# A change to a kernel

A Trainium2 kernel in raw Bass. Each change is traced through the code before it is run; then its result is given, and at the end why.

## The inputs

From the reference program:

~~~python
kernel_name = 'mk_xattn_seq_d1_seqx_r4_64a91f'
~~~

The reference program's inputs, by name, type and shape:

~~~text
x: float32 [16, 112, 320]
ctx_2048: float32 [16, 375, 512]
fside_S_0: float32 [112]
L0_xattn_W_q: float32 [320, 320]
L0_xattn_W_k: float32 [512, 320]
L0_xattn_W_v: float32 [512, 320]
L0_xattn_W_k_ip: float32 [512, 320]
L0_xattn_W_v_ip: float32 [512, 320]
L0_xattn_W_out: float32 [320, 320]
L0_xattn_b_out: float32 [320]
~~~

## The kernel

This version passes the check below. Parts that the changes do not touch are left out, as marked.

~~~python
import concourse.bass as bass
from concourse import mybir
from concourse.alu_op_type import AluOpType as ALU
from contextlib import ExitStack
F32 = mybir.dt.float32
F16 = mybir.dt.float16
ACT = mybir.ActivationFunctionType
AX = mybir.AxisListType
B, S, C = 16, 112, 320
T, E = 375, 512
NIP = 4
TX = T - NIP
H = 20
DH = C // H
P = 128
# ... lines 16 to 22 stand in the diff
HH = H // 2
VW = DH + 1 + NIP
OW = HH * 2 * VW
EPS = 1e-12
SEM_SCALE = 0.5
W_UP = 64.0
G_DOWN = 1.0 / 64.0
Q_SCALE = DH ** -0.5
NM = 10
PIECE_Q, PIECES_K, PIECES_V, PIECES_G = 0, (1, 2, 3), (5, 7, 9), (4, 6, 8)
# ... lines 33 to 37 left out
MAKE_STEP = {0: (0, 0, 2), **{2 * k - 1 + half: (k, half, half + 1) for k in range(1, NM) for half in range(2)}}
TAKE_STEP = {2 * k + 1: k for k in range(NM)}
NX = EC + 1
PIECES_TEXT, PIECE_X = tuple(range(EC)), EC
SPLIT_STEP = {2: 0, 4: 1, 6: 2, 8: 3, 10: 4}
POOL_PIECES = (2, 3, PIECE_X)
DVE_PIECES = tuple(k for k in range(NX) if k not in POOL_PIECES)
# ... lines 45 to 52 stand in the diff
SOFT = len(SOFT_AT)
# ... lines 54 to 61 stand in the diff
    return START_ORDER.index(k) if a.n == 0 else k
def channels(j):
    return P if j < CC - 1 else CR
class Batch:
    def __init__(self, n, odd, pair):
        self.n, self.odd, self.pair = n, odd, pair
    def next(self):
        return Batch(self.n + 1, 1 - self.odd, self.pair + self.odd)
    def last(self):
        return Batch(self.n - 1, 1 - self.odd, self.pair - (1 - self.odd))
def build(nc, x, x_t, ctx_t, ip, ip_t, mask, w_q, w_k, w_v, w_k_ip, w_v_ip, w_out, b_out, out):
    scratch = nc.dram_tensor("v_ip_scratch", (B * NIP, C), F32, kind="Internal").ap()
    stack = ExitStack()
    with stack:
        def sb(name, shape, dt=F32):
            return stack.enter_context(nc.sbuf_tensor(name, shape, dt))
        def ps(name, shape):
            return stack.enter_context(nc.psum_tensor(name, shape, F32))
        def sem(name):
            return stack.enter_context(nc.semaphore(name))
        ident = sb("ident", [P, P])
        ident_16 = sb("ident_16", [P, P], F16)
# ... lines 84 to 117 left out
        k_hi = sb("k_hi", [P, CC, T], F16)
        k_lo = sb("k_lo", [P, CC, T], F16)
        q_hi = sb("q_hi", [P, CC, 2, S_PAD], F16)
        q_lo = sb("q_lo", [P, CC, 2, S_PAD], F16)
        k_st = [sb(f"k_st{i}", [P, NG, T], F16) for i in range(2)]
        q_st = [sb(f"q_st{i}", [P, NG, 2, S_PAD], F16) for i in range(2)]
        gram_hi = [sb(f"gram_hi{i}", [TC, NT, TX], F16) for i in range(2)]
        gram_lo = [sb(f"gram_lo{i}", [TC, NT, TX], F16) for i in range(2)]
        gram_2hi = sb("gram_2hi", [TC, 2, TX], F16)
# ... lines 127 to 135 stand in the diff
        half_sb = [sb(f"half_sb{i}", [S, 2, OW]) for i in range(2)]
        ip_score = [sb(f"ip_score{i}", [S, H, NIP]) for i in range(2)]
        vals = sb("vals", [S, H, VW])
        rsum = sb("rsum", [S, H])
# ... lines 140 to 151 left out
        ps_pT = ps("ps_pT", [P, 512])
        ps_gram = [ps(f"ps_gram{i}", [P, 512]) for i in range(2)]
        ps_val = ps("ps_val", [P, 512])
        ps_prep = [ps(f"ps_prep{i}", [P, 512]) for i in range(2)]
        s_w = [sem(f"s_w{i}") for i in range(4)]
        s_wq, s_wo, s_ip = sem("s_wq"), sem("s_wo"), sem("s_ip")
        s_small = sem("s_small")
        s_ctx, s_x = sem("s_ctx"), [sem(f"s_x{i}") for i in range(2)]
        s_xt = [sem(f"s_xt{i}") for i in range(2)]
        s_ctx0 = [sem(f"s_ctx0_{e}") for e in range(EC)]
        s_vip_out, s_vip_in = sem("s_vip_out"), sem("s_vip_in")
        s_kst = [sem(f"s_kst{i}") for i in range(2)]
        s_qst = [sem(f"s_qst{i}") for i in range(2)]
        s_store = sem("s_store")
        s_zero, s_const, s_qmask, s_wsplit_hi, s_wsplit_lo = (sem(n) for n in ("s_zero", "s_const", "s_qmask", "s_wsplit_hi", "s_wsplit_lo"))
        s_wk_last = sem("s_wk_last")
        s_pool_set, s_fill, s_ipsq, s_ipdiag = sem("s_pool_set"), sem("s_fill"), sem("s_ipsq"), sem("s_ipdiag")
        s_setup_pe, s_setup_ev = sem("s_setup_pe"), sem("s_setup_ev")
        s_prep, s_prep_hi, s_prep_lo, s_part_lo = sem("s_prep"), sem("s_prep_hi"), sem("s_prep_lo"), sem("s_part_lo")
        s_split_hi, s_split_lo, s_split_pool = sem("s_split_hi"), sem("s_split_lo"), sem("s_split_pool")
# ... lines 172 to 179 stand in the diff
        s_fin_exp, s_attn_hi = sem("s_fin_exp"), sem("s_attn_hi")
        s_text_out, s_fin, s_fin_ev = sem("s_text_out"), sem("s_fin"), sem("s_fin_ev")
        SETUP_BANKS = (ps_prep[0], ps_gram[0], ps_gram[1])
        block = stack.enter_context(nc.Block())
        def reached(eng, s, value):
            if not (isinstance(value, int) and value <= 0):
                eng.wait_ge(s, value)
# ... lines 187 to 190 left out
        def load_rows(eng, dst, src, s):
            eng.dma_start(dst[:, 0:CC - 1, 0:C], src[0:(CC - 1) * P, :].rearrange("(c p) n -> p c n", p=P)).then_inc(s, 16)
            eng.dma_start(dst[0:CR, CC - 1, 0:C], src[(CC - 1) * P:C, :]).then_inc(s, 16)
# ... lines 194 to 198 left out
        def q_restack(odd, terms):
            return restack(q_st[odd], (q_hi, q_hi, q_lo, q_lo), terms)
        def k_restack(odd, terms):
            return restack(k_st[odd], (k_hi, k_lo, k_hi, k_lo), terms)
        @block.sync
        def _(sp):
            def load_ctx(a):
                sp.wait_ge(s_split_hi, NX * (a.n - 1) + PIECES_TEXT[-1] + 1)
                sp.wait_ge(s_split_lo, len(DVE_PIECES) * a.n)
                sp.wait_ge(s_split_pool, len(POOL_PIECES) * a.n - 1)
                sp.dma_start(ctx_sb[:, :, :], ctx_t[a.n, :, :].rearrange("(c p) t -> p c t", p=P)).then_inc(s_ctx, 16)
            def load_xt(a):
                reached(sp, s_split_hi, NX * (a.n - 1))
                reached(sp, s_split_pool, len(POOL_PIECES) * (a.n - 1))
                sp.dma_start(xt_sb[a.odd][:, 0:CC - 1, :], x_t[a.n, 0:(CC - 1) * P, :].rearrange("(c p) s -> p c s", p=P)).then_inc(s_xt[a.odd], 16)
                sp.dma_start(xt_sb[a.odd][0:CR, CC - 1, :], x_t[a.n, (CC - 1) * P:C, :]).then_inc(s_xt[a.odd], 16)
# ... lines 215 to 237 stand in the diff
                sp.dma_start(ctx_sb[:, e, :], ctx_t[0, e * P:(e + 1) * P, :]).then_inc(s_ctx0[e], 16)
            sp.wait_ge(s_zero, 1)
            load_xt(Batch(0, 0, 0))
            sp.dma_start(ip_rows[:, :], ip[:, :]).then_inc(s_ip, 16)
            sp.dma_start(ip_T[:, :, :], ip_t.rearrange("(c p) n -> p c n", p=P)).then_inc(s_ip, 16)
            load_context_weight(sp, 2)
            load_context_weight(sp, 1)
            load_xt(Batch(1, 1, 0))
            load_ctx(Batch(1, 1, 0))
            load_context_weight(sp, 3)
            sp.dma_start(bias_sb[:, :], b_out.partition_broadcast(S)).then_inc(s_small, 16)
            sp.dma_start(mask_sb[:, :], mask.rearrange("(s a) -> s a", a=1)).then_inc(s_small, 16)
            sp.wait_ge(s_const, 3)
            stack_q(Batch(0, 0, 0), (0, 1))
# ... lines 252 to 267 stand in the diff
            for x_ in xt_sb:
                nc.gpsimd.memset(x_[:, CC - 1, :], 0.0)
            nc.gpsimd.memset(wq_sb[:, 0:CC - 1, C:CC * P], 0.0)
# ... lines 271 to 273 left out
            nc.gpsimd.memset(ident[:, :], 0.0)
# ... lines 275 to 283 left out
            for t_ in (*text_hi, *text_lo):
                nc.gpsimd.memset(t_[:, :, T:T_PAD], 0.0)
            for t_ in (q_hi, q_lo, pT_hi, pT_lo):
                nc.gpsimd.memset(t_[:, :, :, S:S_PAD], 0.0)
            for t_ in (kip_hi, kip_lo):
                nc.gpsimd.memset(t_[:, CC - 1, :, :], 0.0)
            nc.gpsimd.memset(ident_16[:, :], 0.0).then_inc(s_fill, 1)
            pool.wait_ge(s_fill, 3)
            nc.gpsimd.affine_select(out=ident_16[:, :], in_=ident_16[:, :], compare_op=ALU.not_equal, fill=1.0,
                                    base=0, pattern=[[-1, P]], channel_multiplier=1).then_inc(s_const, 1)
# ... lines 294 to 300 stand in the diff
            nc.gpsimd.memset(vip_diag[:, :, :], 0.0).then_inc(s_pool_set, 1)
            def residual(a):
                pool.wait_ge(s_x[a.odd], 16 * (a.pair + 1))
                reached(pool, s_fin_ev, NF * (a.n - 1))
                nc.gpsimd.tensor_tensor(x_bias[a.odd][:, :], x_sb[a.odd][:, :], bias_sb[:, :], ALU.add).then_inc(s_xbias, 1)
            def batch_k_ip(a):
                reached(pool, s_kst[1 - a.odd], 256 * (a.last().pair + 1))
                for k_, ip in ((k_hi, kip_hi), (k_lo, kip_lo)):
                    last = nc.gpsimd.tensor_copy(k_[:, :, TX:T], ip[:, :, :, bass.ds(a.n, 1)].rearrange("p c n a -> p c (n a)"))
                last.then_inc(s_kip, 1)
# ... lines 311 to 313 left out
            pool.wait_ge(s_pool_set, 1)
            nc.gpsimd.tensor_tensor(ip_norm[:, 2:3], ip_norm[:, 1:2], minus_half[0:B * NIP, 0:1], ALU.pow).then_inc(s_pool_set, 1)
            pool.wait_ge(s_small, 32)
            def split_lo(a, k):
                pool.wait_ge(s_split_hi, NX * a.n + k + 1)
                if k in PIECES_TEXT:
                    hi, lo = (t[a.odd][:, k, 0:T] for t in (text_hi, text_lo))
                    last = nc.gpsimd.tensor_tensor(lo, ctx_sb[:, k, :], hi, ALU.subtract)
# ... lines 322 to 332 stand in the diff
                return nc.gpsimd.tensor_tensor(vals[:, half * HH:(half + 1) * HH, :], o[:, :, 0:VW], o[:, :, VW:2 * VW], ALU.add)
            def inverse_roots(part):
# ... lines 335 to 371 stand in the diff
                        residual(b)
                    if turning and SPLIT_STEP.get(h - 4) in POOL_PIECES:
# ... lines 374 to 380 stand in the diff
            def split3(dst, parts_l, parts_r, chunks, part=None):
                n, total = 0, 3 * chunks
                for c in range(chunks):
                    for a, b_ in ((0, 0), (0, 1), (1, 0)):
                        if part is None or c in part:
                            last = nc.tensor.matmul(dst, parts_l(a, c), parts_r(b_, c), start=(n == 0), stop=(n == total - 1))
# ... lines 387 to 389 left out
            def make(a, k, banks=ps_prep, half0=0, half1=2, at=0):
                bank = banks[place(a, k) % len(banks)]
                text = (text_hi[a.odd], text_lo[a.odd])
                part = range(half0 * EC // 2, half1 * EC // 2)
# ... lines 394 to 400 left out
                if k == PIECE_TURN_G and half0 == 0:
                    pe.wait_ge(s_prep_hi, NM * a.n + place(a, PIECES_G[1]) + 1)
# ... lines 403 to 420 left out
                elif k in PIECES_G:
                    i = PIECES_G.index(k)
                    m, n0 = TROWS[i], i * TC
                    hi, lo = text
# ... lines 425 to 445 left out
            def scores(b, h):
# ... lines 447 to 450 left out
                reached(pe, s_prob, g - 1)
                reached(pe, s_ip_score, g - 1)
                nc.tensor.matmul(ps_score[h % 2][:, 0:T], q_st[b.odd][:, h // 2, h % 2, :], k_st[b.odd][:, h // 2, :],
# ... lines 454 to 499 stand in the diff
                reached(pe, s_fin_ev, NF * f.n + k)
                if k == 0:
                    pe.wait_ge(s_soft, SOFT * (f.n + 1))
                    last = nc.tensor.transpose(bank[0:H * NIP, 0:S], fprob[:, :, :].rearrange("s h n -> s (h n)"), ident[0:S, 0:S])
                elif k == 1:
                    pe.wait_ge(s_vip_in, 16 * H)
                    last = nc.tensor.matmul(bank[0:S, 0:C], fprob_T[:, :], vip_diag[:, f.n, :] if isinstance(f.n, int)
# ... lines 507 to 547 left out
            pe.wait_ge(s_prep_lo, NM)
            pe.wait_ge(s_setup_ev, 4)
            def body(b, prepare, turning, finishing):
                finish_step = FINISH_STEP if prepare else LAST_FINISH_STEP
                for h in range(H):
# ... lines 553 to 558 left out
                    elif prepare:
                        transposes(b.next(), 0)
                    if finishing and h in finish_step:
                        finish(b.last(), finish_step[h], NM * (b.n + 1) + (h // 2 if prepare else 0))
                    products(b, h)
                    if prepare and h in MAKE_STEP:
# ... lines 565 to 570 stand in the diff
        @block.scalar
        def _(act):
            def split_hi(a, k, first=False):
                if k in PIECES_TEXT:
                    if first:
                        act.wait_ge(s_ctx0[k], 16)
                    elif k == 0:
# ... lines 578 to 586 left out
            def make_hi(a, k, banks=ps_prep):
                bank = banks[place(a, k) % len(banks)]
                act.wait_ge(s_prep, NM * a.n + place(a, k) + 1)
# ... lines 590 to 600 left out
                elif k in PIECES_G:
# ... lines 602 to 610 left out
                    last = nc.scalar.activation(val[a.odd][0:m, i, :, DH + 1:VW],
                                                bank[0:m, TX - n0:T - n0].unsqueeze(1).to_broadcast([m, H, NIP]), ACT.Copy, scale=G_DOWN)
                else:
                    i = PIECES_V.index(k)
                    m = TROWS[i]
                    last = nc.scalar.activation(val[a.odd][0:m, i, :, 0:DH], bank[0:m, 0:C].rearrange("p (h d) -> p h d", d=DH),
                                                ACT.Copy, scale=1.0 / W_UP)
                last.then_inc(s_prep_hi, 1)
            def exps(b, h):
# ... lines 620 to 640 stand in the diff
                    reached(act, s_text_out, b.n - 1)
                    reached(act, s_soft, SOFT * (b.n - 2) + SOFT_ARGS)
                nc.scalar.activation(half_sb[b.odd][:, half, :], ps_val[0:S, 0:OW], ACT.Copy).then_inc(s_half, 1)
            def fin_exp(f):
                act.wait_ge(s_soft, SOFT * f.n + SOFT_ARGS)
                reached(act, s_soft, SOFT * f.n)
                nc.scalar.activation(fexp[:, :, :], fused[:, :, :], ACT.Exp).then_inc(s_fin_exp, 1)
            def attn_out(f):
                act.wait_ge(s_fin, NF * f.n + 3)
                nc.scalar.activation(attn_hi[:, :, :].rearrange("p c s -> p (c s)"), ps_prep[1][:, 0:CC * S], ACT.Copy).then_inc(s_attn_hi, 1)
# ... lines 651 to 657 left out
            def split_weight(hi, raw, s, loads):
                act.wait_ge(s, 16 * loads)
                nc.scalar.activation(hi, raw, ACT.Copy, scale=W_UP).then_inc(s_wsplit_hi, 1)
# ... lines 661 to 665 left out
            nc.scalar.activation(wk_last[:, :, 0, :], w_raw[:, :, 0, C - CR:C], ACT.Copy, scale=W_UP).then_inc(s_wk_last, 1)
# ... lines 667 to 672 left out
            act.wait_ge(s_prep_hi, place(start, PIECES_K[-1]) + 1)
            act.wait_ge(s_kip, 1)
            for dst, src in k_restack(0, (0, 2)):
                act.dma_start(dst, src).then_inc(s_kst[0], 16)
            make_hi(start, PIECES_V[0], SETUP_BANKS)
            for k in range(NX):
                split_hi(Batch(1, 1, 0), k)
# ... lines 680 to 696 stand in the diff
                        split_hi(b.next().next(), SPLIT_STEP[h])
                    if finishing and (FINISH_STEP if prepare else LAST_FINISH_STEP).get(h) == 2:
                        attn_out(b.last())
                    if h + 3 < H:
# ... lines 701 to 717 stand in the diff
                act.wait_ge(s_store, 16 * B)
            all_batches(body, tail)
        @block.vector
        def _(dve):
            def low_part(out_, psum, scale, hi):
                return nc.vector.scalar_tensor_tensor(out=out_, in0=psum, scalar=scale, in1=hi, op0=ALU.mult, op1=ALU.subtract)
            def add_part(io, psum, scale):
                return nc.vector.scalar_tensor_tensor(out=io, in0=psum, scalar=scale, in1=io, op0=ALU.mult, op1=ALU.add)
            def split_lo(a, k):
                dve.wait_ge(s_split_hi, NX * a.n + k + 1)
                if k in PIECES_TEXT:
                    hi, lo = (t[a.odd][:, k, 0:T] for t in (text_hi, text_lo))
# ... lines 730 to 733 left out
            def make_lo(a, k, banks=ps_prep):
                bank = banks[place(a, k) % len(banks)]
                dve.wait_ge(s_prep_hi, NM * a.n + place(a, k) + 1)
# ... lines 737 to 751 left out
                elif k in PIECES_G:
# ... lines 753 to 756 left out
                    g, gl, v = gram_hi[a.odd], gram_lo[a.odd], val[a.odd]
                    low_part(gl[0:m, i, n0:n0 + m], bank[0:m, 0:m], G_DOWN, g[0:m, i, n0:n0 + m]).then_inc(s_part_lo, 1)
# ... lines 759 to 767 left out
                else:
                    i = PIECES_V.index(k)
                    m = TROWS[i]
                    last = low_part(val[a.odd][0:m, i, :, VW:VW + DH], bank[0:m, 0:C].rearrange("p (h d) -> p h d", d=DH),
                                    1.0 / W_UP, val[a.odd][0:m, i, :, 0:DH])
                last.then_inc(s_prep_lo, 1)
            def minimum(b, h):
                g = H * b.n + h
# ... lines 776 to 786 stand in the diff
                dve.wait_ge(s_dual, g + 1)
                nc.vector.tensor_tensor_reduce(out=quad_junk[:, h % 2, :], in0=ps_gram[h % 2][0:S, 0:TX], in1=dual[:, h % 2, :], scale=1.0,
                                               scalar=0.0, op0=ALU.mult, op1=ALU.add,
                                               accum_out=quad[b.odd][:, h:h + 1]).then_inc(s_quad, 1)
            def norms(f, k, h0, h1):
                r, n = rsum[:, h0:h1], nrm[:, :, h0:h1]
                if k == 0:
                    return nc.vector.reciprocal(r, vals[:, h0:h1, DH])
                if k == 1:
# ... lines 796 to 809 stand in the diff
                if k:
                    reached(dve, s_soft, SOFT * f.n + k)
                if k < SOFT_NORMS:
                    if k == 0:
# ... lines 814 to 822 stand in the diff
                    last = pair(fused[:, :, :], vals[:, :, DH + 1:VW], over_ip(nrm[:, 0, :]), ALU.mult)
                elif k == 6:
                    inv = ip_inv[:, :, bass.ds(f.n, 1)].rearrange("s n b -> s b n").to_broadcast([S, H, NIP])
                    last = pair(fused[:, :, :], fused[:, :, :], inv, ALU.mult)
                elif k == 7:
                    dve.wait_ge(s_ip_score, H * (f.n + 1))
                    last = pair(fused[:, :, :], fused[:, :, :], ip_score[f.odd][:, :, :], ALU.subtract)
                elif k == 8:
                    last = reduce(fmax[:, 0, :], fused[:, :, :], AX.X, ALU.max)
                elif k == 9:
                    last = pair(fused[:, :, :], fused[:, :, :], over_ip(fmax[:, 0, :]), ALU.subtract)
                elif k == 10:
                    dve.wait_ge(s_fin_exp, f.n + 1)
                    last = reduce(fmax[:, 1, :], fexp[:, :, :], AX.X, ALU.add)
                elif k == 11:
                    last = v.reciprocal(fmax[:, 2, :], fmax[:, 1, :])
                else:
                    reached(dve, s_fin, NF * f.n)
                    last = v.scalar_tensor_tensor(out=fprob[:, :, :], in0=fexp[:, :, :], scalar=mask_sb[:, 0:1], in1=over_ip(fmax[:, 2, :]),
                                                  op0=ALU.mult, op1=ALU.mult)
                last.then_inc(s_soft, 1)
            def finish(f, k):
# ... lines 845 to 848 left out
                elif k == 1:
                    dve.wait_ge(s_text_out, f.n + 1)
                    last = nc.vector.tensor_tensor(attn[:, 0:C], bank[0:S, 0:C], text_out[:, :], ALU.add)
                elif k == 2:
                    dve.wait_ge(s_attn_hi, f.n + 1)
                    hi, lo = (t[:, :, :].rearrange("p c s -> p (c s)") for t in (attn_hi, attn_lo))
# ... lines 855 to 864 left out
            nc.vector.tensor_scalar(q_mask[:, :], q_mask[:, :], -Q_SCALE / W_UP, None, ALU.mult).then_inc(s_qmask, 1)
            for k in range(NX):
                split_lo(start, k)
            def split_weight(n, lo, raw, hi):
                dve.wait_ge(s_wsplit_hi, n + 1)
                low_part(lo, raw, W_UP, hi).then_inc(s_wsplit_lo, 1)
            def copy_q(pieces):
                for dst, src in pieces:
                    nc.vector.tensor_copy(dst, src).then_inc(s_qst[0], 16)
# ... lines 874 to 879 left out
            dve.wait_ge(s_prep_lo, place(start, PIECE_Q) + 1)
# ... lines 881 to 898 left out
            dve.wait_ge(s_prep_lo, place(start, PIECES_K[-1]) + 1)
            dve.wait_ge(s_kip, 1)
            for dst, src in k_restack(0, (3,)):
                nc.vector.tensor_copy(dst, src).then_inc(s_kst[0], 16)
            dve.wait_ge(s_ip, 32)
            nc.vector.tensor_tensor_reduce(out=ip_sq[:, :], in0=ip_rows[:, :], in1=ip_rows[:, :], scale=1.0, scalar=0.0,
                                           op0=ALU.mult, op1=ALU.add, accum_out=ip_norm[:, 0:1]).then_inc(s_chain, 1)
            dve.wait_ge(s_chain, 2)
            nc.vector.tensor_scalar(ip_norm[:, 1:2], ip_norm[:, 0:1], EPS * EPS, None, ALU.max).then_inc(s_ipsq, 1)
            make_lo(start, PIECES_V[0], SETUP_BANKS)
            dve.wait_ge(s_pool_set, 2)
            nc.vector.tensor_scalar(ip_norm[:, 3:4], ip_norm[:, 2:3], SEM_SCALE / G_DOWN, None, ALU.mult).then_inc(s_chain, 1)
            dve.wait_ge(s_chain, 3)
            nc.vector.tensor_scalar(ip_diag[:, :], ident[0:64, 0:64], ip_norm[:, 3:4], None, ALU.mult).then_inc(s_ipdiag, 1)
            for k in range(NX):
                split_lo(Batch(1, 1, 0), k)
            make_lo(start, PIECES_V[1], SETUP_BANKS)
            minimum(start, 0)
            minimum(start, 1)
            dve.wait_ge(s_setup_pe, 2)
            nc.vector.tensor_copy(ip_inv[:, :, :].rearrange("s n b -> s (n b)"), ps_prep[1][0:S, 0:64]).then_inc(s_setup_ev, 1)
# ... lines 920 to 926 stand in the diff
            def body(b, prepare, turning, finishing):
                later = 0 if prepare else SOFT_LATER
                finish_step = FINISH_STEP if prepare else LAST_FINISH_STEP
                def softly(h, place):
                    if finishing and (h - later, place) in SOFT_AT:
                        soft(b.last(), SOFT_AT[h - later, place])
                for h in range(H):
                    if h + 3 < H:
                        minimum(b, h + 3)
                    elif prepare:
# ... lines 937 to 945 stand in the diff
                        finish(b.last(), finish_step[h])
                    softly(h, 1)
                    quadratic(b, h)
# ... lines 949 to 959 stand in the diff
_INS = ['fside_S_0', 'L0_xattn_W_q', 'L0_xattn_W_k', 'L0_xattn_W_v', 'L0_xattn_W_k_ip', 'L0_xattn_W_v_ip',
        'L0_xattn_W_out', 'L0_xattn_b_out']
def kernel(**inputs):
# ... lines 963 to 979 left out
~~~

## The check

Each version is built for the chip and then run in the instruction-level simulator with its race detector on. The run must end, and the outputs must be finite and agree with the reference within bounds. A version can fail by a data race, a semaphore race, a deadlock, NaN or inf, wrong values, a read of memory that it has not written, or a refusal by the build. The simulator fills memory that was never written with NaN and refuses most reads of bytes that still belong to an earlier tile.

## Change 1, to the kernel above

~~~diff
--- before.py
+++ after.py
@@ -16,7 +16,7 @@
 EC = E // P
 CC = (C + P - 1) // P
 CR = C - (CC - 1) * P
-TC = T // 3
+TC = P
 NT = 3
 TROWS = [min(TC, TX - i * TC) for i in range(NT)]
 NG = C // 32
@@ -45,8 +45,11 @@
 NF = 4
 FINISH_STEP = {12: 0, 14: 1, 16: 2, 18: 3}
 LAST_FINISH_STEP = {13: 0, 15: 1, 17: 2, 19: 3}
-VALS_STEP, POW_STEPS, EXP_STEP = 0, (3, 4, 5, 6), 9
-SOFT_AT = {(2, 0): 0, (2, 1): 1, (2, 2): 2, (3, 0): 3,
+HI_SLOTS = LO_SLOTS = 4
+VAL_LATER = 2
+AHEAD_VALS_STEP, AHEAD_NORM_STEPS, AHEAD_POW_STEPS = 13, (14, 15, 16, 17), (18, 19)
+VALS_STEP, POW_STEPS, EXP_STEP = 2, (5, 6), 9
+SOFT_AT = {(3, 1): 0, (3, 2): 1, (4, 0): 2, (4, 1): 3,
            (7, 2): 4, (8, 0): 5, (8, 1): 6, (8, 2): 7, (9, 0): 8, (9, 1): 9,
            (10, 1): 10, (10, 2): 11, (11, 0): 12}
 SOFT_LATER = 1
@@ -54,8 +57,11 @@
 SOFT_NORMS, SOFT_ARGS = 4, 10
 TEXT_OUT_STEP = 8
 K_IP_STEP, RESIDUAL_STEP = 1, 11
-POW_HEADS = H // len(POW_STEPS)
-AHEAD_VALS_STEP, AHEAD_NORM_STEPS, AHEAD_POW_STEPS = 14, (15, 16, 17, 18), (18, 19)
+POWS = len(AHEAD_POW_STEPS) + len(POW_STEPS)
+POW_HEADS = H // POWS
+AHEAD = 1 + SOFT_NORMS
+Q_STACK_STEP, K_STACK_STEP, LOAD_X_STEP = 2, 8, 17
+VIP_AT = {(0, 1): 2, (0, 16): 3, (0, 17): 3, (0, 18): 3, (0, 19): 3, (1, 0): 1, (1, 1): 3, (1, 7): 1, (1, 9): 1}
 S_PAD = P
 T_PAD = NT * P
 def place(a, k):
@@ -127,9 +133,10 @@
         val = [sb(f"val{i}", [TC, NT, H, 2 * VW], F16) for i in range(2)]
         low = sb("low", [S, 4])
         prob = sb("prob", [S, 4, T])
-        pT_hi = sb("pT_hi", [TC, 2, NT, S_PAD], F16)
-        pT_lo = sb("pT_lo", [TC, 2, NT, S_PAD], F16)
-        prob_16 = sb("prob_16", [S, 2, TX], F16)
+        prob_hi = sb("prob_hi", [S, HI_SLOTS, T_PAD], F16)
+        prob_lo = sb("prob_lo", [S, LO_SLOTS, T_PAD], F16)
+        pT_hi = sb("pT_hi", [TC, HI_SLOTS, NT, S_PAD], F16)
+        pT_lo = sb("pT_lo", [TC, LO_SLOTS, NT, S_PAD], F16)
         dual = sb("dual", [S, 2, TX])
         quad_junk = sb("quad_junk", [S, 2, TX])
         quad = [sb(f"quad{i}", [S, H]) for i in range(2)]
@@ -172,8 +179,9 @@
         s_xbias, s_kip = sem("s_xbias"), sem("s_kip")
         s_score, s_low, s_prob = sem("s_score"), sem("s_low"), sem("s_prob")
         s_ip_score = sem("s_ip_score")
-        s_pT, s_pT_hi, s_pT_lo = sem("s_pT"), sem("s_pT_hi"), sem("s_pT_lo")
-        s_prob_16, s_dual = sem("s_prob_16"), sem("s_dual")
+        s_prob_hi, s_prob_lo, s_dual = sem("s_prob_hi"), sem("s_prob_lo"), sem("s_dual")
+        s_pT, s_pT_hi = sem("s_pT"), sem("s_pT_hi")
+        s_pT_lo = [sem(f"s_pT_lo{i}") for i in range(LO_SLOTS)]
         s_gram, s_val, s_quad, s_half = sem("s_gram"), sem("s_val"), sem("s_quad"), sem("s_half")
         s_ahead = sem("s_ahead")
         s_vals, s_chain, s_soft, s_rn = sem("s_vals"), sem("s_chain"), sem("s_soft"), sem("s_rn")
@@ -215,23 +223,32 @@
             def load_x(a):
                 reached(sp, s_xbias, a.n - 1)
                 sp.dma_start(x_sb[a.odd][:, :], x[a.n, :, :]).then_inc(s_x[a.odd], 16)
-            def stack_q(a, terms=range(4)):
-                reached(sp, s_score, H * (a.n - 1))
-                sp.wait_ge(s_prep_lo, NM * a.n + place(a, PIECE_Q) + 1)
-                for dst, src in q_restack(a.odd, terms):
+            def stack_q(a, terms=range(4), part=slice(0, 16)):
+                if part.start == 0:
+                    reached(sp, s_score, H * (a.n - 1))
+                    sp.wait_ge(s_prep_lo, NM * a.n + place(a, PIECE_Q) + 1)
+                for dst, src in q_restack(a.odd, terms)[part]:
                     sp.dma_start(dst, src).then_inc(s_qst[a.odd], 16)
-            def stack_k(a, terms=range(4)):
-                sp.wait_ge(s_prep_lo, NM * a.n + place(a, PIECES_K[-1]) + 1)
-                sp.wait_ge(s_kip, a.n + 1)
-                for dst, src in k_restack(a.odd, terms):
+            def stack_k(a, terms=range(4), part=slice(0, 16)):
+                if part.start == 0:
+                    sp.wait_ge(s_prep_lo, NM * a.n + place(a, PIECES_K[-1]) + 1)
+                    sp.wait_ge(s_kip, a.n + 1)
+                for dst, src in k_restack(a.odd, terms)[part]:
                     sp.dma_start(dst, src).then_inc(s_kst[a.odd], 16)
-            def spread_v_ip():
+            def turn_lo(b, h):
+                g = H * b.n + h
+                sp.wait_ge(s_prob_lo, g + 1)
+                reached(sp, s_val, g + 1 - LO_SLOTS)
+                sp.dma_start_transpose(pT_lo[:, h % LO_SLOTS, :, 0:S], prob_lo[:, h % LO_SLOTS, :]).then_inc(s_pT_lo[h % LO_SLOTS], 16)
+            def bring_v_ip():
                 sp.wait_ge(s_setup_ev, 4)
                 sp.dma_start(scratch[:, :], vip_rows[:, :]).then_inc(s_vip_out, 16)
-                sp.wait_ge(s_vip_out, 16)
-                sp.wait_ge(s_pool_set, 1)
+            def spread_v_ip(h0, h1):
+                if h0 == 0:
+                    sp.wait_ge(s_vip_out, 16)
+                    sp.wait_ge(s_pool_set, 1)
                 vip_view = scratch.rearrange("(n b) c -> n b c", n=NIP)
-                for h in range(H):
+                for h in range(h0, h1):
                     sp.dma_start(vip_diag[h * NIP:(h + 1) * NIP, :, h * DH:(h + 1) * DH],
                                  vip_view[:, :, h * DH:(h + 1) * DH]).then_inc(s_vip_in, 16)
             for e in range(EC):
@@ -252,16 +269,28 @@
             stack_k(Batch(0, 0, 0), (1,))
             load_rows(sp, wo_sb, w_out, s_wo)
             load_x(Batch(0, 0, 0))
+            for h in range(2):
+                turn_lo(Batch(0, 0, 0), h)
             def body(b, prepare, turning, finishing):
-                if turning:
-                    load_ctx(b.next().next())
-                    load_xt(b.next().next())
-                if isinstance(b.n, int) and b.n == 0:
-                    spread_v_ip()
-                if prepare:
-                    stack_q(b.next())
-                    stack_k(b.next())
-                    load_x(b.next())
+                for h in range(H):
+                    if h + 2 < H:
+                        turn_lo(b, h + 2)
+                    elif prepare:
+                        turn_lo(b.next(), h + 2 - H)
+                    if turning and h == 0:
+                        load_ctx(b.next().next())
+                        load_xt(b.next().next())
+                    if (b.n, h) == (0, 0):
+                        bring_v_ip()
+                    if (b.n, h) in VIP_AT:
+                        done = sum(VIP_AT[at] for at in VIP_AT if at < (b.n, h))
+                        spread_v_ip(done, done + VIP_AT[b.n, h])
+                    if prepare and 0 <= h - Q_STACK_STEP < 8:
+                        stack_q(b.next(), part=slice(2 * (h - Q_STACK_STEP), 2 * (h - Q_STACK_STEP) + 2))
+                    if prepare and 0 <= h - K_STACK_STEP < 8:
+                        stack_k(b.next(), part=slice(2 * (h - K_STACK_STEP), 2 * (h - K_STACK_STEP) + 2))
+                    if prepare and h == LOAD_X_STEP:
+                        load_x(b.next())
             all_batches(body, lambda b: None)
         @block.gpsimd
         def _(pool):
@@ -294,7 +323,8 @@
             nc.gpsimd.memset(minus_half[:, :], -0.5)
             nc.gpsimd.memset(ones[:, :], 1.0)
             nc.gpsimd.memset(attn[:, C:CC * P], 0.0)
-            nc.gpsimd.memset(prob[:, :, TX:T], 0.0)
+            nc.gpsimd.memset(prob_hi[:, :, TX:T_PAD], 0.0)
+            nc.gpsimd.memset(prob_lo[:, :, TX:T_PAD], 0.0)
             for v in val:
                 nc.gpsimd.memset(v[:, :, :, DH:DH + 1], 1.0)
                 nc.gpsimd.memset(v[:, :, :, VW + DH:VW + DH + 1], 0.0)
@@ -322,11 +352,12 @@
                 else:
                     last = nc.gpsimd.tensor_tensor(x_lo[:, :, :], xt_sb[a.odd][:, :, :], x_hi[:, :, :], ALU.subtract)
                 last.then_inc(s_split_pool, 1)
-            def duals(b, h):
-                g = H * b.n + h
-                pool.wait_ge(s_prob_16, g + 1)
-                reached(pool, s_quad, g - 1)
-                nc.gpsimd.tensor_tensor(dual[:, h % 2, :], prob[:, h % 4, 0:TX], prob_16[:, h % 2, :], ALU.subtract).then_inc(s_dual, 1)
+            def probs_lo(b, h):
+                g = H * b.n + h
+                pool.wait_ge(s_prob_hi, g + 1)
+                reached(pool, s_pT_lo[h % LO_SLOTS], 16 * (g // LO_SLOTS))
+                nc.gpsimd.tensor_tensor(prob_lo[:, h % LO_SLOTS, 0:TX], prob[:, h % 4, 0:TX], prob_hi[:, h % HI_SLOTS, 0:TX],
+                                        ALU.subtract).then_inc(s_prob_lo, 1)
             def sum_values(f, half):
                 pool.wait_ge(s_half, 2 * f.n + half + 1)
                 o = half_sb[f.odd][:, half, :].rearrange("s (h w) -> s h w", w=2 * VW)
@@ -335,37 +366,36 @@
                 h0 = part * POW_HEADS
                 nc.gpsimd.tensor_tensor(nrm[:, 3, h0:h0 + POW_HEADS], nrm[:, 2, h0:h0 + POW_HEADS],
                                         minus_half[0:S, 0:POW_HEADS], ALU.pow).then_inc(s_rn, 1)
-            def end(f, step, ahead=False):
-                if step == VALS_STEP:
+            def end_ahead(f, step):
+                if step == AHEAD_VALS_STEP:
                     reached(pool, s_text_out, f.n)
                     reached(pool, s_soft, SOFT * (f.n - 1) + SOFT_ARGS)
-                    if not ahead:
-                        sum_values(f, 0)
+                    sum_values(f, 0).then_inc(s_ahead, 1)
+                if step in AHEAD_POW_STEPS:
+                    pool.wait_ge(s_ahead, AHEAD * (f.n + 1))
+                    inverse_roots(AHEAD_POW_STEPS.index(step))
+            def end(f, step):
+                if step == VALS_STEP:
                     sum_values(f, 1).then_inc(s_vals, 1)
-                if step in POW_STEPS and not (ahead and POW_STEPS.index(step) * POW_HEADS < HH):
+                if step in POW_STEPS:
                     pool.wait_ge(s_soft, SOFT * f.n + SOFT_NORMS)
-                    inverse_roots(POW_STEPS.index(step))
+                    inverse_roots(len(AHEAD_POW_STEPS) + POW_STEPS.index(step))
                 if step == TEXT_OUT_STEP:
                     pool.wait_ge(s_vals, f.n + 1)
                     reached(pool, s_fin_ev, NF * f.n)
                     nc.gpsimd.tensor_tensor(text_out[:, :].rearrange("s (h d) -> s h d", d=DH), vals[:, :, 0:DH],
                                             rsum[:, :].unsqueeze(2).to_broadcast([S, H, DH]), ALU.mult).then_inc(s_text_out, 1)
-            duals(Batch(0, 0, 0), 0)
+            for h in range(2):
+                probs_lo(Batch(0, 0, 0), h)
             def body(b, prepare, turning, finishing):
                 for h in range(H):
-                    if h + 1 < H:
-                        duals(b, h + 1)
+                    if h + 2 < H:
+                        probs_lo(b, h + 2)
                     elif prepare:
-                        duals(b.next(), 0)
+                        probs_lo(b.next(), h + 2 - H)
                     if finishing:
                         end(b.last(), h)
-                    if not prepare and h == AHEAD_VALS_STEP:
-                        pool.wait_ge(s_text_out, b.n)
-                        pool.wait_ge(s_soft, SOFT * (b.n - 1) + SOFT_ARGS)
-                        sum_values(b, 0).then_inc(s_ahead, 1)
-                    if not prepare and h in AHEAD_POW_STEPS:
-                        pool.wait_ge(s_ahead, 1 + SOFT_NORMS)
-                        inverse_roots(AHEAD_POW_STEPS.index(h))
+                    end_ahead(b, h)
                     if prepare and h == K_IP_STEP:
                         batch_k_ip(b.next())
                     if h == RESIDUAL_STEP:
@@ -374,7 +404,7 @@
                         split_lo(b.next().next(), SPLIT_STEP[h - 4])
             def tail(b):
                 for step in range(TEXT_OUT_STEP + 1):
-                    end(b.last(), step, ahead=True)
+                    end(b.last(), step)
             all_batches(body, tail)
         @block.tensor
         def _(pe):
@@ -454,46 +484,60 @@
                                  start=True, stop=True).then_inc(s_score, 1)
             def transposes(b, h):
                 g = H * b.n + h
-                pe.wait_ge(s_prob, g + 1)
-                reached(pe, s_pT_lo, g)
+                turned = ps_pT[:, :].bitcast(F16)[:, 0:NT * S]
+                pe.wait_ge(s_prob_hi, g + 1)
+                reached(pe, s_pT_hi, g)
                 for i in range(NT):
-                    last = nc.tensor.transpose(ps_pT[0:TC, i * S:(i + 1) * S], prob[:, h % 4, i * TC:(i + 1) * TC],
-                                               ident[0:S, 0:S])
+                    last = nc.tensor.transpose(turned[:, i * S:(i + 1) * S], prob_hi[:, h % HI_SLOTS, i * TC:(i + 1) * TC],
+                                               ident_16[0:S, 0:S])
                 last.then_inc(s_pT, 1)
+            def gram_part(b, h, i):
+                hi, gh, gl = pT_hi[0:TROWS[i], h % HI_SLOTS, i, :], gram_hi[b.odd], gram_lo[b.odd]
+                nc.tensor.matmul(ps_gram[h % 2][:, 0:TX], hi, gh[0:TROWS[i], i, :], start=(i == 0), stop=False, skip_group_check=True)
+                last = nc.tensor.matmul(ps_gram[h % 2][:, i * TC:TX], hi, gl[0:TROWS[i], i, i * TC:TX], start=False,
+                                        stop=(i == NT - 1), skip_group_check=True)
+                if i == NT - 1:
+                    last.then_inc(s_gram, 1)
+            def val_part(b, h, i):
+                r, o, v = TROWS[i], h % HH * 2 * VW, val[b.odd]
+                nc.tensor.matmul(ps_val[:, o:o + 2 * VW], pT_hi[0:r, h % HI_SLOTS, i, :], v[0:r, i, h, :], start=(i == 0), stop=False,
+                                 skip_group_check=True)
+                last = nc.tensor.matmul(ps_val[:, o:o + VW], pT_lo[0:r, h % LO_SLOTS, i, :], v[0:r, i, h, 0:VW], start=False,
+                                        stop=(i == NT - 1), skip_group_check=True)
+                if i == NT - 1:
+                    last.then_inc(s_val, 1)
+            def values_ready(b, h):
+                g = H * b.n + h
+                pe.wait_ge(s_pT_lo[h % LO_SLOTS], 16 * (g // LO_SLOTS + 1))
+                if h % HH == 0:
+                    reached(pe, s_half, 2 * b.n + h // HH)
             def products(b, h):
                 g = H * b.n + h
                 if h == 0:
                     pe.wait_ge(s_prep_lo, NM * (b.n + 1))
-                pe.wait_ge(s_pT_lo, g + 1)
+                pe.wait_ge(s_pT_hi, g + 1)
                 reached(pe, s_quad, g - 1)
-                gh, gl, v = gram_hi[b.odd], gram_lo[b.odd], val[b.odd]
-                hh = h % HH
-                o = hh * 2 * VW
-                def gram_part(i):
-                    hi = pT_hi[0:TROWS[i], h % 2, i, :]
-                    nc.tensor.matmul(ps_gram[h % 2][:, 0:TX], hi, gh[0:TROWS[i], i, :], start=(i == 0), stop=False, skip_group_check=True)
-                    last = nc.tensor.matmul(ps_gram[h % 2][:, i * TC:TX], hi, gl[0:TROWS[i], i, i * TC:TX], start=False,
-                                            stop=(i == NT - 1), skip_group_check=True)
-                    if i == NT - 1:
-                        last.then_inc(s_gram, 1)
-                def val_part(i):
-                    r = TROWS[i]
-                    nc.tensor.matmul(ps_val[:, o:o + 2 * VW], pT_hi[0:r, h % 2, i, :], v[0:r, i, h, :], start=(i == 0), stop=False,
-                                     skip_group_check=True)
-                    last = nc.tensor.matmul(ps_val[:, o:o + VW], pT_lo[0:r, h % 2, i, :], v[0:r, i, h, 0:VW], start=False,
-                                            stop=(i == NT - 1), skip_group_check=True)
-                    if i == NT - 1:
-                        last.then_inc(s_val, 1)
-                if hh == 0:
+                late = (b, h - VAL_LATER) if h >= VAL_LATER else (b.last(), h - VAL_LATER + H)
+                if g < VAL_LATER:
                     for i in range(NT):
-                        gram_part(i)
-                    reached(pe, s_half, 2 * b.n + h // HH)
+                        gram_part(b, h, i)
+                elif late[1] % HH == 0:
                     for i in range(NT):
-                        val_part(i)
+                        gram_part(b, h, i)
+                    values_ready(*late)
+                    for i in range(NT):
+                        val_part(*late, i)
                 else:
+                    gram_part(b, h, 0)
+                    values_ready(*late)
                     for i in range(NT):
-                        gram_part(i)
-                        val_part(i)
+                        val_part(*late, i)
+                        if i + 1 < NT:
+                            gram_part(b, h, i + 1)
+            def late_values(b, h):
+                values_ready(b, h)
+                for i in range(NT):
+                    val_part(b, h, i)
             def finish(f, k, made):
                 bank = ps_prep[(k + 1) % 2]
                 pe.wait_ge(s_prep_lo, made)
@@ -565,6 +609,8 @@
                         k, half0, half1 = MAKE_STEP[h]
                         make(b.next(), k, half0=half0, half1=half1, at=h)
             def tail(b):
+                for h in range(H - VAL_LATER, H):
+                    late_values(b.last(), h)
                 for k in range(NF):
                     finish(b.last(), k, NM * B)
             all_batches(body, tail)
@@ -620,21 +666,25 @@
                 g = H * b.n + h
                 act.wait_ge(s_low, g + 1)
                 reached(act, s_dual, g - 3)
+                reached(act, s_prob_lo, g - 3)
                 nc.scalar.activation(prob[:, h % 4, 0:TX], ps_score[h % 2][0:S, 0:TX], ACT.Exp, bias=low[:, h % 4:h % 4 + 1],
                                      scale=-1.0).then_inc(s_prob, 1)
                 if h == 0:
                     reached(act, s_soft, SOFT * (b.n - 2) + SOFT_ARGS)
                 nc.scalar.activation(ip_score[b.odd][:, h, :], ps_score[h % 2][0:S, TX:T], ACT.Copy).then_inc(s_ip_score, 1)
+            def turned_out(b, h):
+                g = H * b.n + h
+                act.wait_ge(s_pT, g + 1)
+                reached(act, s_val, g + 1 - HI_SLOTS)
+                turned = ps_pT[:, :].bitcast(F16)[:, 0:NT * S]
+                nc.scalar.activation(pT_hi[:, h % HI_SLOTS, :, 0:S], turned.rearrange("p (c s) -> p c s", s=S), ACT.Copy).then_inc(s_pT_hi, 1)
             def probs_hi(b, h):
                 g = H * b.n + h
-                act.wait_ge(s_pT, g + 1)
-                reached(act, s_val, g - 1)
-                nc.scalar.activation(pT_hi[:, h % 2, :, 0:S], ps_pT[0:TC, 0:NT * S].rearrange("p (c s) -> p c s", s=S), ACT.Copy).then_inc(s_pT_hi, 1)
-            def halve(b, h):
-                g = H * b.n + h
                 act.wait_ge(s_prob, g + 1)
-                reached(act, s_dual, g - 1)
-                nc.scalar.activation(prob_16[:, h % 2, :], prob[:, h % 4, 0:TX], ACT.Copy, scale=0.5).then_inc(s_prob_16, 1)
+                reached(act, s_pT, g + 1 - HI_SLOTS)
+                reached(act, s_prob_lo, g + 1 - HI_SLOTS)
+                reached(act, s_dual, g + 1 - HI_SLOTS)
+                nc.scalar.activation(prob_hi[:, h % HI_SLOTS, 0:TX], prob[:, h % 4, 0:TX], ACT.Copy).then_inc(s_prob_hi, 1)
             def half_out(b, half):
                 act.wait_ge(s_val, H * b.n + (half + 1) * HH)
                 if half == 0:
@@ -680,17 +730,18 @@
             make_hi(start, PIECES_V[1], SETUP_BANKS)
             exps(start, 0)
             exps(start, 1)
+            probs_hi(start, 0)
             make_hi(start, PIECES_V[2], SETUP_BANKS)
-            probs_hi(start, 0)
-            halve(start, 0)
+            probs_hi(start, 1)
+            turned_out(start, 0)
             exps(start, 2)
             split_weight(wo_hi[:, :, :], wo_sb[:, :, :], s_wo, 2)
             def body(b, prepare, turning, finishing):
                 for h in range(H):
                     if h + 1 < H:
-                        probs_hi(b, h + 1)
+                        turned_out(b, h + 1)
                     elif prepare:
-                        probs_hi(b.next(), 0)
+                        turned_out(b.next(), 0)
                     if prepare and h in TAKE_STEP:
                         make_hi(b.next(), TAKE_STEP[h])
                     if turning and h in SPLIT_STEP:
@@ -701,17 +752,20 @@
                         exps(b, h + 3)
                     elif prepare:
                         exps(b.next(), h + 3 - H)
-                    if h % HH == HH - 1:
-                        half_out(b, h // HH)
-                    if h + 1 < H:
-                        halve(b, h + 1)
+                    if h + 2 < H:
+                        probs_hi(b, h + 2)
                     elif prepare:
-                        halve(b.next(), 0)
+                        probs_hi(b.next(), h + 2 - H)
+                    if h == HH - 1 + VAL_LATER:
+                        half_out(b, 0)
+                    if finishing and h == VAL_LATER - 1:
+                        half_out(b.last(), 1)
                     if finishing and h == EXP_STEP + (0 if prepare else SOFT_LATER):
                         fin_exp(b.last())
                     if finishing and h == H - 1:
                         store(b.last())
             def tail(b):
+                half_out(b.last(), 1)
                 fin_exp(b.last())
                 attn_out(b.last())
                 store(b.last())
@@ -776,11 +830,12 @@
                 dve.wait_ge(s_score, g + 1)
                 reached(dve, s_prob, g - 3)
                 nc.vector.tensor_reduce(low[:, h % 4:h % 4 + 1], ps_score[h % 2][0:S, 0:TX], AX.X, ALU.min).then_inc(s_low, 1)
-            def probs_lo(b, h):
-                g = H * b.n + h
-                dve.wait_ge(s_pT_hi, g + 1)
-                nc.vector.tensor_tensor(pT_lo[:, h % 2, :, 0:S], ps_pT[0:TC, 0:NT * S].rearrange("p (c s) -> p c s", s=S),
-                                        pT_hi[:, h % 2, :, 0:S], ALU.subtract).then_inc(s_pT_lo, 1)
+            def duals(b, h):
+                g = H * b.n + h
+                dve.wait_ge(s_prob_hi, g + 1)
+                reached(dve, s_quad, g - 1)
+                nc.vector.scalar_tensor_tensor(out=dual[:, h % 2, :], in0=prob[:, h % 4, 0:TX], scalar=2.0, in1=prob_hi[:, h % HI_SLOTS, 0:TX],
+                                               op0=ALU.mult, op1=ALU.subtract).then_inc(s_dual, 1)
             def quadratic(b, h):
                 g = H * b.n + h
                 dve.wait_ge(s_gram, g + 1)
@@ -796,14 +851,14 @@
                     return nc.vector.tensor_tensor(n[:, 0, :], quad[f.odd][:, h0:h1], r, ALU.mult)
                 if k == 2:
                     return nc.vector.tensor_tensor(n[:, 1, :], n[:, 0, :], r, ALU.mult)
-                return nc.vector.tensor_scalar(n[:, 2, :], n[:, 1, :], 2.0 / G_DOWN, EPS * EPS, ALU.mult, ALU.max)
+                return nc.vector.tensor_scalar(n[:, 2, :], n[:, 1, :], 1.0 / G_DOWN, EPS * EPS, ALU.mult, ALU.max)
             def norms_ahead(f, k):
-                dve.wait_ge(s_ahead, k + 1)
+                dve.wait_ge(s_ahead, AHEAD * f.n + k + 1)
                 if k == 0:
                     dve.wait_ge(s_quad, H * f.n + HH)
                     dve.wait_ge(s_text_out, f.n)
                 norms(f, k, 0, HH).then_inc(s_ahead, 1)
-            def soft(f, k, ahead=False):
+            def soft(f, k):
                 def over_ip(v):
                     return v.unsqueeze(2).to_broadcast([S, H, NIP])
                 v, reduce, pair = nc.vector, nc.vector.tensor_reduce, nc.vector.tensor_tensor
@@ -814,9 +869,9 @@
                         dve.wait_ge(s_vals, f.n + 1)
                         dve.wait_ge(s_quad, H * (f.n + 1))
                         reached(dve, s_text_out, f.n)
-                    last = norms(f, k, HH if ahead else 0, H)
+                    last = norms(f, k, HH, H)
                 elif k == 4:
-                    dve.wait_ge(s_rn, len(POW_STEPS) * (f.n + 1))
+                    dve.wait_ge(s_rn, POWS * (f.n + 1))
                     reached(dve, s_fin_exp, f.n)
                     last = pair(nrm[:, 0, :], nrm[:, 3, :], rsum[:, :], ALU.mult)
                 elif k == 5:
@@ -920,7 +975,7 @@
             dve.wait_ge(s_setup_pe, 3)
             nc.vector.tensor_copy(vip_rows[:, :], ps_val[0:64, 0:C]).then_inc(s_setup_ev, 1)
             make_lo(start, PIECES_V[2], SETUP_BANKS)
-            probs_lo(start, 0)
+            duals(start, 0)
             minimum(start, 2)
             split_weight(3, wo_lo[:, :, :], wo_sb[:, :, :], wo_hi[:, :, :])
             dve.wait_ge(s_small, 32)
@@ -937,9 +992,9 @@
                         minimum(b.next(), h + 3 - H)
                     softly(h, 0)
                     if h + 1 < H:
-                        probs_lo(b, h + 1)
+                        duals(b, h + 1)
                     elif prepare:
-                        probs_lo(b.next(), 0)
+                        duals(b.next(), 0)
                     if prepare and h in TAKE_STEP:
                         make_lo(b.next(), TAKE_STEP[h])
                     if finishing and h in finish_step:
@@ -949,11 +1004,11 @@
                     softly(h, 2)
                     if turning and SPLIT_STEP.get(h) in DVE_PIECES:
                         split_lo(b.next().next(), SPLIT_STEP[h])
-                    if not prepare and h in AHEAD_NORM_STEPS:
+                    if h in AHEAD_NORM_STEPS:
                         norms_ahead(b, AHEAD_NORM_STEPS.index(h))
             def tail(b):
                 for k in range(SOFT):
-                    soft(b.last(), k, ahead=True)
+                    soft(b.last(), k)
                 for k in range(NF):
                     finish(b.last(), k)
             all_batches(body, tail)
~~~

### Trace

1. Hunks in order.
- `TC = P`: NT=3, so TROWS goes from 125/125/121 to 128/128/115.
- Step tables: POWS=4, POW_HEADS=5, AHEAD=5, VAL_LATER=2, four hi and four lo slots, VIP_AT.
- Buffers: `prob_16` goes; `prob_hi`, `prob_lo` [112,4,384] fp16 come; `pT_hi`, `pT_lo` get four slots.
- Semaphores: `s_prob_hi`, `s_prob_lo`, four `s_pT_lo`.
- SP: stacks are sliced, `turn_lo` is a DMA transpose, v_ip is spread in parts.
- Pool: pad memsets, `probs_lo`, `end_ahead` for every batch.
- PE: fp16 transposes into `ps_pT`, values two heads late.
- ACT: `turned_out`, `probs_hi`, moved `half_out`. DVE: `duals`, factor 1.0, norms ahead in every batch.

2. Shapes. Do 128-row chunks overrun? Starts are 0, 128, 256; 256+128=384=T_PAD, and `text_hi` is zeroed on T:T_PAD. Rows in `val` and gram run to TROWS, 115 at the end. The ip columns `bank[0:m, TX - n0:T - n0]` give 115:119 for i=2. The turned gram piece is in left-out lines. Space grows by 3072·2 + 1536·2 − 1484 = 7732 bytes per partition; the total cannot be formed from what is printed.

3. fp16 transpose. Is a 2-byte PSUM output legal? The Trainium skill's PSUM page says transposes write the input dtype uncast, in pairs forming 4-byte words, correct when runs are even and start on a word. Input is fp16, the view is fp16, runs are 112 elements at byte offsets 0, 224, 448. ACT then reads fp16 from PSUM, which is allowed. 672 bytes fit one bank.

4. Pads. PE reads `prob_hi` columns 256:384 for chunk 2. ACT writes 0:371; `memset(prob_hi[:, :, TX:T_PAD], 0.0)` writes the rest. ACT waits `s_kip, 1` before the first `probs_hi`; that increment comes from `batch_k_ip`, whose first call is in left-out lines. For `prob_lo`, Pool itself writes both parts before `s_prob_lo`.

5. DMA transpose. 112 partitions are a multiple of 16, dtype is 2-byte, destination is SBUF, and 384 columns form three 128-blocks matching `pT_lo[:, slot, :, 0:S]`. Slot pitches are 768 bytes on both sides, chunk pitch 256 bytes, so 32-byte alignment holds if the base has it. Could two transposing streams corrupt? Every printed transpose is issued by SP; ACT issues `dma_start` copies. One stream only.

6. Slot reuse for g=4, slot 0. `probs_hi` waits `s_pT` 1, `s_prob_lo` 1, `s_dual` 1, all readers of head 0. `probs_lo` waits `s_pT_lo[0]` 16, so the first DMA has landed. `turn_lo` waits `s_val` 1, `turned_out` the same; gram(0) precedes val(0) on PE. `exps(4)` waits `s_dual` 1 and `s_prob_lo` 1, and these cover ACT's own earlier read too, since `duals` and `probs_lo` first wait `s_prob_hi` 1. For g=20 slot 0 wants 16·5=80 before writing, and heads 0,4,8,12,16 give it. Since 20 divides by 4, slots continue across batches. Each lo semaphore has one DMA in flight, so partial counts cannot satisfy a wait.

7. `ps_pT`: PE waits `s_pT_hi` ≥ g, ACT waits `s_pT` ≥ g+1, and DVE no longer reads it. No bank overlap there.

8. Late values. At (b,0) and (b,1) PE does heads 18, 19 of b−1; at g<2 only gram. Head 0 of b at step 2 waits `s_half` 2b, supplied by ACT's `half_out(b.last(), 1)` at step 1, which waits `s_val` 20b, reached by products(b,1). Head 10 at step 12 waits 2b+1, supplied at ACT step 11 after head 9 at products(11). Each head finishes before the next starts in `ps_val`; the interleaved gram parts use another bank, so clearing bits does no harm. Are `val[1-odd]` rows overwritten first? Pieces 4 onward are made by PE from step 7, after products(1), and `make_hi` waits `s_prep`. That orders it. The tail does heads 18, 19 before `finish`.

9. Does SP block itself? Before the body it waits `s_prob_lo` 1 and 2, which need exps 0 and 1 and ACT setup only. In step h it turns head h+2, needing `probs_hi` from ACT step h and `s_val` ≥ h−1 (head h−2, PE step h). `stack_k` at step 8 waits piece 3, taken at step 7, and `s_kip` from Pool step 1. Step 15 ends k stacking; it needs head 17 probabilities and head 13 values, both available before next-batch scores are consumed at step 17. `load_x` at 17 precedes the next batch's residual at 11. No cycle appears.

10. VIP_AT sums to 2+3+3+3+3+1+3+1+1=20, so `s_vip_in` reaches 320 by (1,9), before PE's finish 1 at step 14 of batch 1. This needs b.n to be the integer 1; `all_batches` is left out. The same applies to `if g < VAL_LATER` and `g // LO_SLOTS`: if g is a runtime value, a comparison used as a Python condition is a question. `place` already evaluates `a.n == 0`, which answers equality only. The lines that decide this are not printed.

11. Norms. Step 13 Pool sums half 0 (`s_half` 2b+1 from step 11) and raises `s_ahead` to 5n+1; DVE steps 14–17 raise it to 5n+5; Pool 18, 19 do heads 0–9. Next batch, steps 5, 6 do parts 2, 3 after soft 0 to 3. `s_rn` gains 4 per batch, equal to POWS. Are old `rsum` and `nrm` still read? `wait_ge(s_text_out, f.n)` puts b−1's Pool reads before the rewrite; DVE's own reads are covered by its `s_soft` waits in `soft`. `vals` is guarded by `SOFT * (f.n - 1) + SOFT_ARGS`. At n=0 the `s_text_out` wait is for 0, met at once. Tail steps 0–8 give `s_vals`, parts 2 and 3, and text out.

12. Arithmetic. Old: (p − hi/2)·2/G_DOWN. New: (2p − hi)·1/G_DOWN. These are equal. `duals` waits `s_prob_hi` g+1 and `s_quad` g−1; its two SBUF inputs both start at partition 0. `prob` reaches DVE through ACT's own `s_prob` wait.

13. Weighing. No printed line yields a certain fault. The riskiest new access is the DMA write to `pT_lo` slots while PE reads them; `reached(sp, s_val, g + 1 - LO_SLOTS)` and the per-slot wait in `values_ready` close it. The remaining risk lies in runtime batch numbers at `g < VAL_LATER`, in the sliced restack result, and in unprinted users of TC. The forecast is a pass.

Verdict before the run: it passes the check (chance of passing: 66 in 100).

### Result

The version passed the check. It also gave the right result on a Trainium2 chip.

## Why change 1 passed

A near version failed with a data race:

~~~text
PsumBankConflict: PSUM bank conflict (core 0): PE WRITE(ps_pT) and the earlier Activation READ(ps_pT) both use PSUM bank 2, partitions 0-31, and nothing orders them: the earlier instruction is Activation instruction #49 and engine PE is only synchronized with Activation instructions through #48.
Prior Instruction I-13835 : ACT Activation wait:S[s_pT]>=1 out=[dt.float16@pT_hi_set:[[1536, 128], [128, 3], [1, 112]]] in=[dt.float16@ps_pT_set:[[1024, 128], [1, 336]], 0, 1, 0] func=ActivationFunctionType.Copy  update:S[s_pT_hi]++1
[cut]
~~~

From that version to this one:

~~~diff
--- before.py
+++ after.py
@@ -485,7 +485,7 @@
             def transposes(b, h):
                 g = H * b.n + h
-                turned = ps_pT[:, :].bitcast(F16)[:, 512 * (h % 2):512 * (h % 2) + NT * S]
+                turned = ps_pT[:, :].bitcast(F16)[:, 0:NT * S]
                 pe.wait_ge(s_prob_hi, g + 1)
-                reached(pe, s_pT_hi, g - 1)
+                reached(pe, s_pT_hi, g)
                 for i in range(NT):
                     last = nc.tensor.transpose(turned[:, i * S:(i + 1) * S], prob_hi[:, h % HI_SLOTS, i * TC:(i + 1) * TC],
@@ -677,5 +677,5 @@
                 act.wait_ge(s_pT, g + 1)
                 reached(act, s_val, g + 1 - HI_SLOTS)
-                turned = ps_pT[:, :].bitcast(F16)[:, 512 * (h % 2):512 * (h % 2) + NT * S]
+                turned = ps_pT[:, :].bitcast(F16)[:, 0:NT * S]
                 nc.scalar.activation(pT_hi[:, h % HI_SLOTS, :, 0:S], turned.rearrange("p (c s) -> p c s", s=S), ACT.Copy).then_inc(s_pT_hi, 1)
             def probs_hi(b, h):
@@ -834,4 +834,5 @@
                 g = H * b.n + h
                 dve.wait_ge(s_prob_hi, g + 1)
+                reached(dve, s_quad, g - 1)
                 nc.vector.scalar_tensor_tensor(out=dual[:, h % 2, :], in0=prob[:, h % 4, 0:TX], scalar=2.0, in1=prob_hi[:, h % HI_SLOTS, 0:TX],
                                                op0=ALU.mult, op1=ALU.subtract).then_inc(s_dual, 1)
~~~

The easiest place to break is `ps_pT`, a single 2 KiB bank that PE writes for every head while ACT empties it. The skill page on PSUM gives the rule: engines must be kept apart by bank and quadrant, not by address, and a TensorE write beside a ScalarE read collides even on disjoint columns. Here `reached(pe, s_pT_hi, g)` holds head g's transposes until ACT has copied out heads 0 to g-1, and `act.wait_ge(s_pT, g + 1)` orders the other direction.

The near version offset the halves by `512 * (h % 2)` fp16 elements. That is 1024 bytes, still inside the same bank, yet it waited only for `g - 1`. For head 1 that value is 0, so no wait was issued. PE then had only `s_prob_hi` >= 2, which by the printed setup order is `probs_hi(start, 1)`, directly before `turned_out(start, 0)`. This fits the message: PE is synchronized through Activation #48, and the unordered read of `ps_pT` in bank 2 is #49, waiting `s_pT` >= 1.

In the kernel before the change, `reached(pe, s_pT_lo, g)` gave the protection: DVE raised `s_pT_lo` after its own read, which itself waited for ACT's `s_pT_hi`. DVE no longer reads this bank, so `s_pT_hi` is enough.

The trace in hindsight. The forecast was right. Step 7 decided it: PE waits `s_pT_hi` ≥ g and ACT waits `s_pT` ≥ g+1 on the single bank. Step 13 nevertheless named the `pT_lo` slots as the riskiest access; the near run shows how little separates `ps_pT` from a conflict.

Step 9 is false in "need exps 0 and 1 and ACT setup only": `s_prob_lo` is raised by Pool's `probs_lo`, after its own setup, and `exps` waits for DVE's `s_low`. The pass settles that no deadlock follows.

Steps 2, 4 and 10 rested on left-out lines: the space total and turned gram piece, the first `batch_k_ip` call, and `all_batches`. The result settles the space, the runtime comparison and the v_ip doubts.

To carry over. When a reader of a PSUM tile is removed or moved and its semaphore wait is replaced, check that the writer still waits for the remaining reader of the whole bank; splitting one bank into column halves does not permit overlap between engines.
